# A change to a kernel

A Trainium2 kernel in Tile. Each change is traced through the code before it is run; then its result is given, and at the end why.

## The reference

~~~python
import numpy as np
import jax
import jax.numpy as jnp
def _softmax(x, axis=-1):
    return jax.nn.softmax(x, axis=axis)
def _gelu(x):
    return jax.nn.gelu(x, approximate=True)
def _silu(x):
    return jax.nn.silu(x)
def _sigmoid(x):
    return jax.nn.sigmoid(x)
def _layernorm(x, axis=-1, eps=1e-5):
    m = jnp.mean(x, axis=axis, keepdims=True)
    v = jnp.var(x, axis=axis, keepdims=True)
    return (x - m) / jnp.sqrt(v + eps)
def _scatter_add(tgt, idx, src, axis=0):
    return tgt.at[idx].add(src)
def _segment_sum(src, seg, n):
    return jax.ops.segment_sum(src, seg, n)
kernel_name = 'mk_adj_preln_d2_adj_256_894209'
def setup_inputs(seed: int = 0):
    np.random.seed(seed)
    _w = jnp.asarray
    def _rec_inputs():
        import jax
        import jax.numpy as jnp
        _gk = jax.random.key(seed)
        x = -0.0002928 + 1 * jax.random.normal(jax.random.fold_in(_gk, 1), (16, 1024, 256), jnp.float32)
        _a = jax.random.bernoulli(jax.random.fold_in(_gk, 2), 0.03125, (16, 1024, 1024))
        _a = jnp.logical_or(_a, jnp.eye(1024, dtype=bool))
        adj = _a.astype(jnp.int32)
        return x, adj
    x, adj = _rec_inputs()
    def _L0_gnn_setup():
        import jax, jax.numpy as jnp
        import numpy as np
        B, N, DIN, DOUT, H = (8, 2048, 256, 256, 8)
        HD = DOUT // H
        SCALE = HD ** (-0.5)
        key = jax.random.key(seed)
        ks = jax.random.split(key, 10)
        x = jax.random.normal(ks[0], (B, N, DIN), dtype=jnp.float32)
        adj = jax.random.randint(ks[1], (B, N, N), 0, 2, dtype=jnp.int32)
        eye = jnp.eye(N, dtype=jnp.int32)
        adj = jnp.maximum(adj, eye[None])
        s_in = (2.0 / DIN) ** 0.5
        s_out = (2.0 / DOUT) ** 0.5
        Wq = jax.random.normal(ks[2], (DOUT, DIN), dtype=jnp.float32) * s_in
        Wk = jax.random.normal(ks[3], (DOUT, DIN), dtype=jnp.float32) * s_in
        Wv = jax.random.normal(ks[4], (DOUT, DIN), dtype=jnp.float32) * s_in
        Wo = jax.random.normal(ks[5], (DOUT, DOUT), dtype=jnp.float32) * s_out
        bq = jnp.zeros((DOUT,), jnp.float32)
        bk = jnp.zeros((DOUT,), jnp.float32)
        bv = jnp.zeros((DOUT,), jnp.float32)
        bo = jnp.zeros((DOUT,), jnp.float32)
        return {'x': x, 'adj': adj, 'Wq': Wq, 'bq': bq, 'Wk': Wk, 'bk': bk, 'Wv': Wv, 'bv': bv, 'Wo': Wo, 'bo': bo}
    _L0_gnn_all = _L0_gnn_setup()
    _L0_gnn_in = {k: v for k, v in _L0_gnn_all.items() if k in ('Wq', 'bq', 'Wk', 'bk', 'Wv', 'bv', 'Wo', 'bo', )}
    del _L0_gnn_all
    def _L1_gnn_setup():
        import jax, jax.numpy as jnp
        import numpy as np
        LEAKY_SLOPE = 0.2
        NEG_INF = -9000000000000000.0
        def _edge_scores(h, a_k):
            e = jnp.einsum('bid,bjd->bij', h * a_k[:, 0], h)
            return jax.nn.leaky_relu(e, negative_slope=LEAKY_SLOPE)
        key = jax.random.key(seed)
        k1, k2, k3, k4, k5, k6 = jax.random.split(key, 6)
        B, N, D = (32, 512, 256)
        hidden = jax.random.normal(k1, (B, N, D), dtype=jnp.float32)
        adj = jax.random.randint(k2, (B, N, N), 0, 5, dtype=jnp.int32)
        a_0 = jax.random.normal(k3, (D, 1), dtype=jnp.float32)
        a_1 = jax.random.normal(k4, (D, 1), dtype=jnp.float32)
        a_2 = jax.random.normal(k5, (D, 1), dtype=jnp.float32)
        a_3 = jax.random.normal(k6, (D, 1), dtype=jnp.float32)
        return {'hidden': hidden, 'adj': adj, 'a_0': a_0, 'a_1': a_1, 'a_2': a_2, 'a_3': a_3}
    _L1_gnn_all = _L1_gnn_setup()
    _L1_gnn_in = {k: v for k, v in _L1_gnn_all.items() if k in ('a_0', 'a_1', 'a_2', 'a_3', )}
    del _L1_gnn_all
    return {
        "x": x,
        "adj": adj,
        "L0_gnn_Wq": _L0_gnn_in["Wq"],
        "L0_gnn_bq": _L0_gnn_in["bq"],
        "L0_gnn_Wk": _L0_gnn_in["Wk"],
        "L0_gnn_bk": _L0_gnn_in["bk"],
        "L0_gnn_Wv": _L0_gnn_in["Wv"],
        "L0_gnn_bv": _L0_gnn_in["bv"],
        "L0_gnn_Wo": _L0_gnn_in["Wo"],
        "L0_gnn_bo": _L0_gnn_in["bo"],
        "L1_gnn_a_0": _L1_gnn_in["a_0"],
        "L1_gnn_a_1": _L1_gnn_in["a_1"],
        "L1_gnn_a_2": _L1_gnn_in["a_2"],
        "L1_gnn_a_3": _L1_gnn_in["a_3"],
    }
def reference(x, adj, L0_gnn_Wq, L0_gnn_bq, L0_gnn_Wk, L0_gnn_bk, L0_gnn_Wv, L0_gnn_bv, L0_gnn_Wo, L0_gnn_bo, L1_gnn_a_0, L1_gnn_a_1, L1_gnn_a_2, L1_gnn_a_3):
    import jax
    import jax.numpy as jnp
    def _L0_gnn_ref(x, adj, Wq, bq, Wk, bk, Wv, bv, Wo, bo):
        import jax, jax.numpy as jnp
        import numpy as np
        B, N, DIN, DOUT, H = (8, 2048, 256, 256, 8)
        HD = DOUT // H
        SCALE = HD ** (-0.5)
        b, n, _ = x.shape
        def proj(W, bias):
            y = jnp.einsum('bnf,of->bno', x, W) + bias
            return y.reshape(b, n, H, HD).transpose(0, 2, 1, 3)
        Q, K, V = (proj(Wq, bq), proj(Wk, bk), proj(Wv, bv))
        scores = jnp.einsum('bhnd,bhmd->bhnm', Q, K) * SCALE
        mask = adj[:, None, :, :] == 0
        scores = jnp.where(mask, -jnp.inf, scores)
        attn = jax.nn.softmax(scores, axis=-1)
        attn = jnp.nan_to_num(attn, nan=0.0)
        out = jnp.einsum('bhnm,bhmd->bhnd', attn, V)
        out = out.transpose(0, 2, 1, 3).reshape(b, n, DOUT)
        return jnp.einsum('bno,po->bnp', out, Wo) + bo
    def _L1_gnn_ref(hidden, adj, a_0, a_1, a_2, a_3):
        import jax, jax.numpy as jnp
        import numpy as np
        LEAKY_SLOPE = 0.2
        NEG_INF = -9000000000000000.0
        def _edge_scores(h, a_k):
            e = jnp.einsum('bid,bjd->bij', h * a_k[:, 0], h)
            return jax.nn.leaky_relu(e, negative_slope=LEAKY_SLOPE)
        h = hidden
        e_0 = _edge_scores(h, a_0)
        e_1 = _edge_scores(h, a_1)
        e_2 = _edge_scores(h, a_2)
        e_3 = _edge_scores(h, a_3)
        scores = jnp.where(adj == 1, e_0, NEG_INF)
        scores = jnp.where(adj == 2, e_1, scores)
        scores = jnp.where(adj == 3, e_2, scores)
        scores = jnp.where(adj == 4, e_3, scores)
        alpha = jax.nn.softmax(scores, axis=-1)
        return jnp.einsum('bij,bjd->bid', alpha, h)
    h = jnp.maximum(_layernorm(x, axis=-1), 0.0)
    x = x + _L0_gnn_ref(h, adj, L0_gnn_Wq, L0_gnn_bq, L0_gnn_Wk, L0_gnn_bk, L0_gnn_Wv, L0_gnn_bv, L0_gnn_Wo, L0_gnn_bo)
    h = jnp.maximum(_layernorm(x, axis=-1), 0.0)
    x = x + _L1_gnn_ref(h, adj, L1_gnn_a_0, L1_gnn_a_1, L1_gnn_a_2, L1_gnn_a_3)
    return x
_drawn_inputs = setup_inputs
def setup_inputs(seed=0):
    import zlib
    import numpy as np
    out = dict(_drawn_inputs(seed))
    spreads = {'L0_gnn_bq': (0.0, 0.362),
     'L0_gnn_bk': (0.0, 0.8),
     'L0_gnn_bv': (0.0, 0.1),
     'L0_gnn_bo': (0.0, 0.1)}
    factors = {}
    for name, (base, spread) in spreads.items():
        noise = np.random.default_rng([zlib.crc32(name.encode()), seed]).standard_normal(out[name].shape)
        drawn = base * np.exp(spread * noise) if base else spread * noise
        out[name] = jnp.asarray(drawn.astype(out[name].dtype))
    for name, factor in factors.items():
        out[name] = (out[name] * factor).astype(out[name].dtype)
    return out
~~~

## The kernel

This version passes the check below. Parts that the changes do not touch are left out, as marked.

~~~python
from contextlib import ExitStack
import concourse.bass as bass
import concourse.tile as tile
from concourse import mybir
from concourse.masks import make_identity
from concourse._compat import with_exitstack
F32 = mybir.dt.float32
F32R = mybir.dt.float32r
BF16 = mybir.dt.bfloat16
I32 = mybir.dt.int32
U16 = mybir.dt.uint16
AF = mybir.ActivationFunctionType
ALU = mybir.AluOpType
AX = mybir.AxisListType
P = 128
HEADS = 8
HD = 32
GROUP = 4
N_KINDS = 4
EPS = 1e-5
# ... lines 21 to 27 stand in the diff
    ctx: ExitStack,
    tc: tile.TileContext,
    x: bass.AP,
    adj: bass.AP,
    wq: bass.AP,
# ... lines 33 to 43 left out
    out: bass.AP,
):
    nc = tc.nc
    B, N, D = x.shape
    NT = N // P
# ... lines 49 to 69 stand in the diff
    with nc.allow_non_contiguous_dma(reason="a few hundred elements, once"):
        nc.sync.dma_start(out=bq_t, in_=bq.rearrange("(c p) -> p c", p=P))
        nc.sync.dma_start(out=bk_t, in_=bk.rearrange("(c p) -> p c", p=P))
        for k, a in enumerate((a_0, a_1, a_2, a_3)):
            nc.sync.dma_start(out=a_t[:, :, k], in_=a.rearrange("(c p) o -> p (c o)", p=P))
    bv_t = const.tile([P, D], F32, name="bv_t")
    bo_t = const.tile([P, D], F32, name="bo_t")
    nc.sync.dma_start(out=bv_t, in_=bv.partition_broadcast(P))
    nc.sync.dma_start(out=bo_t, in_=bo.partition_broadcast(P))
    def transposed_weight(w, name):
        rows = work.tile([P, NC, D], F32, tag="p", name=f"{name}_rows", bufs=4)
        nc.sync.dma_start(out=rows, in_=w.rearrange("(c p) f -> p c f", p=P))
        wt = const.tile([P, NC, D], F32, name=name)
        tr = ps_tr.tile([P, 4, P], F32, tag="tr", name=f"{name}_tr")
# ... lines 84 to 92 left out
    def norm_of(mv, n, tag):
# ... lines 94 to 97 left out
        half = small.tile(shape, F32, tag=f"half{tag}")
# ... lines 99 to 103 left out
        for _ in range(3):
# ... lines 105 to 108 left out
            g.tensor_tensor(r, r, sq, ALU.mult)
        shift = small.tile(shape, F32, tag=f"shift{tag}")
        g.tensor_tensor(shift, mv[:, :, 0], r, ALU.mult)
        g.tensor_scalar(shift, shift, -1.0, None, ALU.mult)
        return r, shift
    def stats_of(xt, mv):
        st = small.tile([P, nc.vector.BN_STATS_DIM], F32, tag="bnst")
        nc.vector.bn_stats(out=st, in_=xt)
        nc.vector.bn_aggr(out=mv, in_=st)
    qds, kds, vs, keysets = {}, {}, {}, {}
    class Piece:
# ... lines 120 to 125 stand in the diff
            if tag == "pT":
                return ptp.tile(shape, dtype, tag=tag, name=tag)
            return work.tile(shape, dtype, tag=tag, name=tag, bufs=4 if tag == "p" else bufs)
        def load(self):
            self.x = self.buffer(0, [P, self.n, D])
            nc.sync.dma_start(
                out=self.x, in_=x[self.b, self.cols, :].rearrange("(t p) d -> p t d", p=P)
            )
        def stats(self):
            mv = small.tile([P, self.n, nc.vector.BN_AGGR_DIM], F32, tag=f"mv0{self.n}")
            for t in range(self.n):
                stats_of(self.x[:, t, :], mv[:, t, :])
            self.norm = norm_of(mv, self.n, f"0{self.n}")
        def normed(self):
            r, shift = self.norm
            self.h = self.buffer(1, [P, self.n, D])
            for t in range(self.n):
                nc.scalar.activation(
                    self.h[:, t, :], self.x[:, t, :], AF.Relu,
                    bias=shift[:, t : t + 1], scale=r[:, t : t + 1],
                )
# ... lines 147 to 170 stand in the diff
                    lhsT=wT[:, fc, oc * P : (oc + 1) * P],
                    rhs=self.hT[:, fc, :],
# ... lines 173 to 183 stand in the diff
                lo, ps, bias[:, oc : oc + 1], hi.bitcast(F32), ALU.add, ALU.subtract
            )
# ... lines 186 to 202 stand in the diff
                        ps,
                        lhsT=self.hT[:, fc, t * P : (t + 1) * P],
                        rhs=wvT[:, fc, :],
                        start=(fc == 0),
                        stop=(fc == NC - 1),
                    )
                if self.n > 1:
                    self.biased(t)
        def biased(self, t=0):
# ... lines 212 to 222 stand in the diff
        def __init__(self, b, t):
            self.b, self.t = b, t
            self.rows = slice(t * P, (t + 1) * P)
            self.probs, self.turned = {}, {}
        def load_queries(self):
            self.qt = work.tile([P, HEADS, P], F32R, tag="qt")
            for twice in range(2):
                nc.sync.dma_start(
                    out=self.qt[twice * 2 * HD : (twice + 1) * 2 * HD].bitcast(F32),
                    in_=qds[self.b].rearrange("c r l d n -> (l d) (c r) n")[:, :, self.rows],
                )
        def load(self):
            self.adj = work.tile([P, N], I32, tag="adj")
            nc.sync.dma_start(out=self.adj, in_=adj[self.b, self.rows, :])
# ... lines 237 to 255 stand in the diff
                cols = slice(nh * HALF, (nh + 1) * HALF)
                nc.tensor.matmul(
                    self.ps[:, cols],
                    lhsT=self.qt[:, h, :],
                    rhs=keysets[self.b][h][:, cols],
# ... lines 261 to 263 left out
        def softmax_max(self, h):
            p = work.tile([P, N], F32, tag="p", bufs=4)
            nmx = small.tile([P, 1], F32, tag="nmx")
            nc.vector.tensor_tensor_reduce(
                out=p, in0=self.ps, in1=self.neg, scale=-SCALE, scalar=FLOOR,
                op0=ALU.add, op1=ALU.min, accum_out=nmx,
            )
            self.probs[h] = (p, nmx)
        def softmax_exp(self, h):
            p, nmx = self.probs[h]
            nc.scalar.activation(p, p, AF.Exp, bias=nmx, scale=-1.0, accum_out=self.sums[:, h : h + 1])
        def turn(self, h, half):
# ... lines 276 to 318 stand in the diff
            stats_of(self.x1, mv[:, 0, :])
            self.norm = norm_of(mv, 1, "1")
            if self.t == 0:
# ... lines 322 to 336 stand in the diff
            jj = half * 4 + j
            nc.tensor.transpose(tr[:, j, :], p[:, jj * P : (jj + 1) * P], ident)
        copy(pT[:, half * 4 : half * 4 + 4, :], tr)
    class Edges:
        def __init__(self, b, t):
            self.b, self.t = b, t
            self.rows = slice(t * P, (t + 1) * P)
        def load(self):
# ... lines 345 to 352 stand in the diff
                    self.ha[:, c], h1Ts[self.b][:, c, self.rows], a_t[:, c, 0:1], 0.0, ALU.mult, ALU.add
# ... lines 354 to 360 stand in the diff
                self.e = ps_e.tile([P, N], F32, tag="e", name="e")
            for c in range(NC):
                nc.tensor.matmul(
                    self.e[:, cols],
                    lhsT=self.ha[:, c, :],
                    rhs=h1Ts[self.b][:, c, cols],
                    start=(c == 0),
                    stop=(c == NC - 1),
                )
        def softmax_max(self):
            self.sel = work.tile([P, N], F32, tag="sel", bufs=1)
            top = small.tile([P, 1], F32, tag="top")
            nc.vector.tensor_tensor_reduce(
                out=self.sel, in0=self.e, in1=self.neg, scale=-1.0, scalar=3e38,
                op0=ALU.add, op1=ALU.min, accum_out=top,
            )
            self.nmx = small.tile([P, 1], F32, tag="nmx1")
            nc.vector.scalar_tensor_tensor(self.nmx, top, SLOPE, top, ALU.mult, ALU.min)
            nc.vector.scalar_tensor_tensor(self.sel, self.sel, SLOPE, self.sel, ALU.mult, ALU.min)
        def softmax_exp(self):
            self.total = small.tile([P, 1], F32, tag="total")
            nc.scalar.activation(
                self.sel, self.sel, AF.Exp, bias=self.nmx, scale=-1.0, accum_out=self.total
# ... lines 384 to 393 stand in the diff
            for j in range(half * NT // 2, (half + 1) * NT // 2):
                nc.tensor.matmul(
                    self.o, lhsT=self.pT[:, j, :], rhs=h1s[self.b][:, j, :],
                    start=(j == 0), stop=(j == NT - 1),
                )
        def store(self):
            rec = small.tile([P, 1], F32, tag="rec1")
            nc.vector.reciprocal(rec, self.total)
            ot = work.tile([P, D], F32, tag="ot")
            nc.vector.scalar_tensor_tensor(ot, self.o, rec, self.x1, ALU.mult, ALU.add)
            nc.sync.dma_start(out=out[self.b, self.rows, :], in_=ot)
    def layer_1_of_kinds(b):
        h1 = graph.tile([P, NT, D], F32, tag="h1", name=f"h1g_{b}")
        h1T = graph.tile([P, NC, N], F32, tag="h1T", name=f"h1Tg_{b}")
        for t in range(NT):
            rows = slice(t * P, (t + 1) * P)
            xt = work.tile([P, D], F32, tag="x1")
            nc.sync.dma_start(out=xt, in_=x1ds[b][rows, :])
            mv = small.tile([P, 1, nc.vector.BN_AGGR_DIM], F32, tag="mv1")
# ... lines 413 to 419 stand in the diff
        for t in range(NT):
            rows = slice(t * P, (t + 1) * P)
            at = work.tile([P, N], I32, tag="adj")
# ... lines 423 to 429 stand in the diff
            for k in range(N_KINDS):
                ha = work.tile([P, NC, P], F32, tag="ha")
                for c in range(NC):
                    nc.gpsimd.tensor_scalar(
                        ha[:, c], h1T[:, c, rows], a_t[:, c, k : k + 1], 0.0, ALU.mult, ALU.add
                    )
                is_k = work.tile([P, N], U16, tag="neg")
                nc.vector.tensor_scalar(is_k, code, float(k + 1), None, ALU.is_equal)
                e = ps_e.tile([P, N], F32, tag="e", name="eg")
                for nh in range(N // HALF):
                    cols = slice(nh * HALF, (nh + 1) * HALF)
                    for c in range(NC):
                        nc.tensor.matmul(
                            e[:, cols], lhsT=ha[:, c, :], rhs=h1T[:, c, cols],
                            start=(c == 0), stop=(c == NC - 1),
                        )
                nc.vector.copy_predicated(sel, is_k, e)
            nc.vector.scalar_tensor_tensor(sel, sel, SLOPE, sel, ALU.mult, ALU.max)
            nmx = small.tile([P, 1], F32, tag="nmx1")
            nc.vector.tensor_reduce(nmx, sel, AX.X, ALU.max, negate=True)
            total = small.tile([P, 1], F32, tag="total")
            nc.scalar.activation(sel, sel, AF.Exp, bias=nmx, scale=1.0, accum_out=total)
# ... lines 452 to 458 stand in the diff
            nc.vector.reciprocal(rec, total)
            ot = work.tile([P, D], F32, tag="ot")
            nc.vector.scalar_tensor_tensor(ot, o, rec, xt, ALU.mult, ALU.add)
            nc.sync.dma_start(out=out[b, rows, :], in_=ot)
    def attend_of(s):
        return Attend(*divmod(s, NT)) if 0 <= s < B * NT else None
    def edges_of(s):
        s -= LAG
        return Edges(*divmod(s, NT)) if 0 <= s < B * NT else None
    def piece_of(s):
        s += LEAD
        return Piece(*divmod(s, NT)) if s < B * NT else None
    with tc.manual_schedule():
        first = [Piece(0, 0, 4), Piece(0, 4, 4)]
        piece_was = Piece(1, 0)
        for piece in (*first, piece_was):
            piece.load()
        for piece in (*first, piece_was):
            piece.stats()
            piece.normed()
        for piece in first:
            piece.turn()
        for piece in first:
# ... lines 482 to 504 stand in the diff
                ending, eh = (now, h - 1) if h >= 1 else (was, HEADS - 1)
                turning, th = (now, h - 2) if h >= 2 else (was, HEADS + h - 2)
                if now:
# ... lines 508 to 616 stand in the diff
            skip_runtime_bounds_check_because="the result of a comparison is 0 or 1",
        )
    with tc.If(found(B) > 0):
        for b in range(B):
            with tc.If(found(b) > 0):
                layer_1_of_kinds(b)
_INS = [
    "x", "adj",
# ... lines 625 to 627 left out
def kernel(**inputs):
# ... lines 629 to 633 left out
    for name in _INS:
        a = np.ascontiguousarray(inputs[name])
        arrays[f"in_{name}"] = a
        args.append(nc.dram_tensor(f"in_{name}", a.shape, mybir.dt.from_np(a.dtype), kind="ExternalInput").ap())
    shape = inputs["x"].shape
    args.append(nc.dram_tensor("out_0", shape, F32, kind="ExternalOutput").ap())
# ... lines 640 to 643 left out
~~~

## The check

Each version is built for the chip and then run in the instruction-level simulator with its race detector on. The run must end, and the outputs must be finite and agree with the reference within bounds. A version can fail by a data race, a semaphore race, a deadlock, NaN or inf, wrong values, a read of memory that it has not written, or a refusal by the build. The simulator fills memory that was never written with NaN and refuses most reads of bytes that still belong to an earlier tile. Tile gives a tile its slot at its first write; tiles of one tag take their slots in the order in which the code first writes them, while other ready work may be reordered; a deadlock over slots is found when the kernel is built.

## Change 1, to the kernel above

~~~diff
--- before.py
+++ after.py
@@ -21,7 +21,7 @@
 SLOPE = 0.2
 NEG_INF = -9000000000000000.0
 MASKED = -1e30
-KIND = 1
+BY_BLOCKS = (0, 2, 4, 6)
 FLOOR = 1e28
 @with_exitstack
 def gnn_kernel(
@@ -49,21 +49,29 @@
     NC = D // P
     SCALE = HD ** (-0.5)
     HALF = 512
+    NB = P // HD
     LAG = NT + 1
     LEAD = NT + 1
     const = ctx.enter_context(tc.tile_pool(name="const", bufs=1))
     graph = ctx.enter_context(tc.tile_pool(name="graph", bufs=2))
     keys = ctx.enter_context(tc.tile_pool(name="keys", bufs=1))
     work = ctx.enter_context(tc.tile_pool(name="work", bufs=2))
-    ptp = ctx.enter_context(tc.tile_pool(name="ptp", bufs=5))
+    ptp = ctx.enter_context(tc.tile_pool(name="ptp", bufs=8))
     dram = ctx.enter_context(tc.tile_pool(name="dram", bufs=2, space=bass.MemoryType.DRAM))
     small = ctx.enter_context(tc.tile_pool(name="small", bufs=4))
     ps_s = ctx.enter_context(tc.tile_pool(name="ps_s", bufs=1, space=bass.MemoryType.PSUM))
     ps_e = ctx.enter_context(tc.tile_pool(name="ps_e", bufs=1, space=bass.MemoryType.PSUM))
     ps_tr = ctx.enter_context(tc.tile_pool(name="ps_tr", bufs=2, space=bass.MemoryType.PSUM))
     ps_acc = ctx.enter_context(tc.tile_pool(name="ps_acc", bufs=2, space=bass.MemoryType.PSUM))
+    banks = [ps_acc.tile([P, 2, D], F32, tag=f"acc{i}", name=f"acc{i}", bufs=1) for i in range(2)]
+    places = [banks[i % 2][:, i // 2, :] for i in range(4)]
+    def place(width):
+        places.append(places.pop(0))
+        return places[-1][:, :width]
     ident = const.tile([P, P], F32, name="ident")
     make_identity(nc, ident)
+    less_half = const.tile([P, 1], F32, name="less_half")
+    nc.vector.memset(less_half, -0.5)
     bq_t = const.tile([P, NC], F32, name="bq_t")
     bk_t = const.tile([P, NC], F32, name="bk_t")
     a_t = const.tile([P, NC, N_KINDS], F32, name="a_t")
@@ -120,6 +128,7 @@
         def __init__(self, b, first, n=1):
             self.b, self.first, self.n = b, first, n
             self.cols = slice(first * P, (first + n) * P)
+            self.projected, self.halved = [], []
             self.tags = ("xin", "h0", "hT", "hi", "lo") if n == 1 else ("adj", "pT", "qt", "p", "p")
         def buffer(self, i, shape, dtype=F32, bufs=2):
             tag = self.tags[i]
@@ -147,24 +156,30 @@
         def turn(self):
             self.hT = self.buffer(2, [P, NC, self.n * P])
             for c in range(NC):
-                if c == 0 or self.n > 1:
-                    tr = ps_acc.tile([P, NC if self.n == 1 else self.n, P], F32, tag="acc", name="trn0")
+                if self.n > 1:
+                    tr = ps_tr.tile([P, self.n, P], F32, tag="tr", name="trn0")
+                elif c == 0:
+                    tr = place(NC * P).rearrange("p (c n) -> p c n", c=NC)
                 for t in range(self.n):
                     nc.tensor.transpose(
                         tr[:, c if self.n == 1 else t, :], self.h[:, t, c * P : (c + 1) * P], ident
                     )
                 if self.n > 1:
                     nc.scalar.copy(self.hT[:, c, :], tr.rearrange("p t n -> p (t n)"))
-            if self.n == 1:
-                nc.scalar.copy(self.hT, tr)
+            self.h_ps = tr
+        def turned(self):
+            nc.scalar.copy(self.hT, self.h_ps)
         def project(self, which, oc):
             wT, bias = ((wkT, bk_t), (wqT, bq_t))[which]
             b, w = self.b, self.n * P
             if b not in kds:
-                kds[b] = dram.tile([NC, GROUP, 2, 2, HD, N], F32, tag="kd", name=f"kd_{b}")
+                kds[b] = dram.tile([NC, GROUP, 2, HD, N], F32, tag="kd", name=f"kd_{b}")
             if b not in qds and which == 1:
                 qds[b] = dram.tile([NC, GROUP, 2, HD, N], F32, tag="qd", name=f"qd_{b}")
-            ps = ps_acc.tile([P, w], F32, tag="acc", name="proj")
+            if self.n > 1:
+                ps = ps_tr.tile([P, w], F32, tag="tr", name="proj")
+            else:
+                ps = place(w)
             for fc in range(NC):
                 nc.tensor.matmul(
                     ps,
@@ -173,11 +188,14 @@
                     start=(fc == 0),
                     stop=(fc == NC - 1),
                 )
-            hi = self.buffer(3, [P, w], F32R, 4)
+            self.projected.append((which, oc, ps, bias))
+        def high(self):
+            which, oc, ps, bias = self.projected.pop(0)
+            hi = self.buffer(3, [P, self.n * P], F32R, 4)
             nc.scalar.activation(hi, ps, AF.Identity, bias=bias[:, oc : oc + 1])
-            self.projected = (which, oc, ps, bias, hi)
+            self.halved.append((which, oc, ps, bias, hi))
         def split(self):
-            which, oc, ps, bias, hi = self.projected
+            which, oc, ps, bias, hi = self.halved.pop(0)
             b, w = self.b, self.n * P
             lo = self.buffer(4, [P, w], F32R, 4)
             nc.vector.scalar_tensor_tensor(
@@ -186,17 +204,14 @@
             for part, src in enumerate((hi, lo)):
                 rows = src.bitcast(F32)
                 queue = nc.scalar if self.n > 1 and part == 1 else nc.sync
-                if which == 0:
-                    for twice in range(2):
-                        queue.dma_start(out=kds[b][oc, :, part, twice, :, self.cols], in_=rows)
-                else:
-                    queue.dma_start(out=qds[b][oc, :, part, :, self.cols], in_=rows)
+                halves = (kds, qds)[which][b]
+                queue.dma_start(out=halves[oc, :, part, :, self.cols], in_=rows)
         def values(self):
             b = self.b
             if b not in vs:
                 vs[b] = graph.tile([P, NT, D], F32, tag="v", name=f"v_{b}")
             for t in range(self.n):
-                ps = ps_acc.tile([P, D], F32, tag="acc", name="vproj")
+                ps = place(D)
                 self.vproj = ps
                 for fc in range(NC):
                     nc.tensor.matmul(
@@ -212,11 +227,26 @@
             nc.vector.tensor_tensor(vs[self.b][:, self.first + t, :], self.vproj, bv_t, ALU.add)
     def load_key(b, h):
         kt = keys.tile([P, N], F32R, tag=f"k{h}", name=f"k{h}_{b}")
-        nc.sync.dma_start(
-            out=kt.bitcast(F32),
-            in_=kds[b][h // GROUP, h % GROUP].rearrange("l w d n -> (l w d) n"),
+        halves = kds[b][h // GROUP, h % GROUP]
+        for part in range(2):
+            nc.sync.dma_start(
+                out=kt[part * 2 * HD : (part + 1) * 2 * HD].bitcast(F32),
+                in_=halves[part].unsqueeze(0).to_broadcast([2, HD, N]),
+            )
+        keysets.setdefault(b, {})[h] = kt
+    def blocks_of(p, inner="q"):
+        blocks = work.tile([P, NB, NT * HD], F32, tag="blocks")
+        order = "p b (j q) -> p b j q" if inner == "q" else "p b (q j) -> p b j q"
+        nc.vector.transpose(
+            blocks.rearrange(order, j=NT), p.rearrange("p (j k b) -> p b j k", j=NT, b=NB)
         )
-        keysets.setdefault(b, {})[h] = kt
+        return blocks
+    def placed(blocks, pT):
+        for a in range(NB):
+            nc.sync.dma_start(
+                out=pT[:, a * NT * HD : (a + 1) * NT * HD], in_=blocks[a * HD : (a + 1) * HD]
+            )
+        return pT
     h1s, h1Ts, x1ds = {}, {}, {}
     kinds_seen = const.tile([P, B * NT], F32, name="kinds_seen")
     class Attend:
@@ -237,19 +267,16 @@
             self.xb = work.tile([P, D], F32, tag="xb")
             nc.sync.dma_start(out=self.xb, in_=x[self.b, self.rows, :])
         def mask(self):
-            code = work.tile([P, N], BF16, tag="code0", bufs=1)
-            nc.gpsimd.tensor_scalar(code, self.adj, 5.0, -1.0, ALU.min, ALU.max)
+            self.neg = work.tile([P, N], BF16, tag="neg")
+            nc.gpsimd.tensor_scalar(self.neg, self.adj, 0.0, MASKED, ALU.is_equal, ALU.mult)
             nc.gpsimd.tensor_tensor(self.xb, self.xb, bo_t, ALU.add)
-            self.code = code
+            self.sums = small.tile([P, HEADS], F32, tag="sums")
         def flag(self):
-            return kinds_seen[:, self.b * NT + self.t : self.b * NT + self.t + 1]
-        def mask_scores(self):
-            code = self.code
-            nc.vector.tensor_reduce(self.flag(), code, AX.X, ALU.max)
-            self.neg = work.tile([P, N], BF16, tag="neg")
-            nc.vector.tensor_scalar(self.neg, code, 0.0, MASKED, ALU.is_equal, ALU.mult)
-            self.sums = small.tile([P, HEADS], F32, tag="sums")
-            self.oT = work.tile([P, NC, P], F32, tag="oT")
+            i = self.b * NT + self.t
+            nc.scalar.activation(
+                self.adj.bitcast(F32), self.adj, AF.Square, bias=less_half,
+                accum_out=kinds_seen[:, i : i + 1],
+            )
         def scores(self, h):
             self.ps = ps_s.tile([P, N], F32, tag="s", name="s")
             for nh in range(N // HALF):
@@ -276,43 +303,49 @@
             if half == 0:
                 self.turned[h] = ptp.tile([P, NT, P], F32, tag="pT", name="pT")
             turn_half(self.probs[h][0], self.turned[h], half)
-        def reciprocals(self, g):
-            rec = small.tile([P, GROUP], F32, tag="rec")
-            nc.vector.tensor_scalar(rec, self.sums[:, g * GROUP : (g + 1) * GROUP], 1e-30, None, ALU.max)
+        def turn_blocks(self, h):
+            self.blocks = blocks_of(self.probs[h][0])
+        def place_blocks(self, h):
+            pT = placed(self.blocks, ptp.tile([P, N], F32, tag="pT", name="pT"))
+            self.turned[h] = pT.rearrange("p (a j q) -> p j a q", a=NB, j=NT)
+        def reciprocals(self):
+            rec = small.tile([P, HEADS], F32, tag="rec")
+            nc.vector.tensor_scalar(rec, self.sums, 1e-30, None, ALU.max)
             nc.vector.reciprocal(rec, rec)
-            self.wide = work.tile([P, GROUP, HD], F32, tag="wide", bufs=1)
-            nc.vector.tensor_copy(self.wide, rec.unsqueeze(2).to_broadcast([P, GROUP, HD]))
+            self.wide = work.tile([P, HEADS, HD], F32, tag="wide", bufs=1)
+            nc.gpsimd.tensor_copy(self.wide, rec.unsqueeze(2).to_broadcast([P, HEADS, HD]))
         def turn_reciprocals(self):
-            wide = self.wide
-            tr = ps_acc.tile([P, P], F32, tag="acc", name="trr")
-            nc.tensor.transpose(tr, wide.rearrange("p g d -> p (g d)"), ident)
-            self.recT = work.tile([P, P], F32, tag="recT", bufs=1)
-            nc.scalar.copy(self.recT, tr)
-        def combine(self, g):
-            heads = range(g * GROUP, (g + 1) * GROUP)
-            self.o = ps_acc.tile([P, P], F32, tag="acc", name="o")
-            for j in range(NT):
-                for h in heads:
-                    r = slice((h % GROUP) * HD, (h % GROUP + 1) * HD)
-                    nc.tensor.matmul(
-                        self.o[r, :],
-                        lhsT=vs[self.b][:, j, h * HD : (h + 1) * HD],
-                        rhs=self.turned[h][:, j, :],
-                        start=(j == 0),
-                        stop=(j == NT - 1),
-                    )
-        def combined(self, g):
-            nc.vector.tensor_tensor(self.oT[:, g, :], self.o, self.recT, ALU.mult)
+            self.rec_ps = place(NC * P).rearrange("p (c n) -> p c n", c=NC)
+            for g in range(NC):
+                heads = self.wide[:, g * GROUP : (g + 1) * GROUP, :]
+                nc.tensor.transpose(self.rec_ps[:, g, :], heads.rearrange("p g d -> p (g d)"), ident)
+        def turned_reciprocals(self):
+            self.recT = work.tile([P, NC, P], F32, tag="recT", bufs=1)
+            nc.scalar.copy(self.recT, self.rec_ps)
+        def combine(self):
+            self.o = place(NC * P).rearrange("p (c n) -> p c n", c=NC)
+            for g in range(NC):
+                for j in range(NT):
+                    for r in range(GROUP):
+                        h = g * GROUP + r
+                        pT = self.turned[h]
+                        nc.tensor.matmul(
+                            self.o[r * HD : (r + 1) * HD, g, :],
+                            lhsT=vs[self.b][:, j, h * HD : (h + 1) * HD],
+                            rhs=pT[:, j],
+                            start=(j == 0),
+                            stop=(j == NT - 1),
+                        )
+        def combined(self):
+            self.oT = work.tile([P, NC, P], F32, tag="oT")
+            nc.vector.tensor_tensor(self.oT, self.o, self.recT, ALU.mult)
         def output(self):
-            self.y = ps_acc.tile([P, D], F32, tag="acc", name="y")
+            self.y = place(D)
             for g in range(NC):
                 nc.tensor.matmul(
                     self.y, lhsT=self.oT[:, g, :], rhs=woT[:, g, :], start=(g == 0), stop=(g == NC - 1)
                 )
         def residual(self):
-            if self.t == 0:
-                h1s[self.b] = graph.tile([P, NT, D], F32, tag="h1", name=f"h1_{self.b}")
-                h1Ts[self.b] = graph.tile([P, NC, N], F32, tag="h1T", name=f"h1T_{self.b}")
             self.x1 = work.tile([P, D], F32, tag="x1")
             nc.vector.tensor_tensor(self.x1, self.y, self.xb, ALU.add)
             mv = small.tile([P, 1, nc.vector.BN_AGGR_DIM], F32, tag="mv1")
@@ -322,15 +355,20 @@
                 x1ds[self.b] = dram.tile([N, D], F32, tag=f"x1d{self.b}", name=f"x1d_{self.b}", bufs=1)
             nc.sync.dma_start(out=x1ds[self.b][self.rows, :], in_=self.x1)
         def normed(self):
+            if self.t == 0:
+                h1s[self.b] = graph.tile([P, NT, D], F32, tag="h1", name=f"h1_{self.b}")
+                h1Ts[self.b] = graph.tile([P, NC, N], F32, tag="h1T", name=f"h1T_{self.b}")
             r, shift = self.norm
             nc.scalar.activation(
                 h1s[self.b][:, self.t, :], self.x1, AF.Relu, bias=shift[:, 0:1], scale=r[:, 0:1]
             )
         def turn_normed(self):
-            tr = ps_acc.tile([P, NC, P], F32, tag="acc", name="trn")
+            tr = place(NC * P).rearrange("p (c n) -> p c n", c=NC)
             for c in range(NC):
                 nc.tensor.transpose(tr[:, c, :], h1s[self.b][:, self.t, c * P : (c + 1) * P], ident)
-            nc.scalar.copy(h1Ts[self.b][:, :, self.rows], tr)
+            self.h1_ps = tr
+        def turned_normed(self):
+            nc.scalar.copy(h1Ts[self.b][:, :, self.rows], self.h1_ps)
     def turn_half(p, pT, half, copy=nc.scalar.copy):
         tr = ps_tr.tile([P, 4, P], F32, tag="tr", name="trp")
         for j in range(4):
@@ -345,8 +383,6 @@
             self.adj = work.tile([P, N], I32, tag="adj")
             nc.sync.dma_start(out=self.adj, in_=adj[self.b, self.rows, :])
         def prepare(self):
-            self.code = work.tile([P, N], BF16, tag="code1", bufs=1)
-            nc.gpsimd.tensor_scalar(self.code, self.adj, 5.0, 0.0, ALU.min, ALU.max)
             self.ha = work.tile([P, NC, P], F32, tag="ha")
             for c in range(NC):
                 nc.gpsimd.tensor_scalar(
@@ -354,7 +390,7 @@
                 )
         def mask(self):
             self.neg = work.tile([P, N], BF16, tag="neg1", bufs=1)
-            nc.vector.tensor_scalar(self.neg, self.code, float(KIND), MASKED, ALU.not_equal, ALU.mult)
+            nc.gpsimd.tensor_scalar(self.neg, self.adj, 0.0, MASKED, ALU.is_equal, ALU.mult)
         def score(self, nh):
             cols = slice(nh * HALF, (nh + 1) * HALF)
             if nh == 0:
@@ -384,10 +420,11 @@
             )
             self.x1 = work.tile([P, D], F32, tag="x1b")
             nc.sync.dma_start(out=self.x1, in_=x1ds[self.b][self.rows, :])
-        def turn(self, half):
-            if half == 0:
-                self.pT = ptp.tile([P, NT, P], F32, tag="pT1", name="pT1", bufs=1)
-            turn_half(self.sel, self.pT, half, nc.vector.tensor_copy)
+        def turn_blocks(self):
+            self.blocks = blocks_of(self.sel, "j")
+        def place_blocks(self):
+            pT = placed(self.blocks, ptp.tile([P, N], F32, tag="pT1", name="pT1", bufs=1))
+            self.pT = pT.rearrange("p (n j) -> p j n", j=NT)
         def gather(self, half):
             if half == 0:
                 self.o = ps_e.tile([P, D], F32, tag="e", name="o1")
@@ -413,7 +450,7 @@
             stats_of(xt, mv[:, 0, :])
             r, shift = norm_of(mv, 1, "1")
             nc.scalar.activation(h1[:, t, :], xt, AF.Relu, bias=shift[:, 0:1], scale=r[:, 0:1])
-            tr = ps_acc.tile([P, NC, P], F32, tag="acc", name="trn")
+            tr = place(NC * P).rearrange("p (c n) -> p c n", c=NC)
             for c in range(NC):
                 nc.tensor.transpose(tr[:, c, :], h1[:, t, c * P : (c + 1) * P], ident)
             nc.scalar.copy(h1T[:, :, rows], tr)
@@ -423,7 +460,7 @@
             nc.sync.dma_start(out=at, in_=adj[b, rows, :])
             xt = work.tile([P, D], F32, tag="x1b")
             nc.sync.dma_start(out=xt, in_=x1ds[b][rows, :])
-            code = work.tile([P, N], BF16, tag="code1", bufs=1)
+            code = work.tile([P, N], BF16, tag="neg1", bufs=1)
             nc.gpsimd.tensor_scalar(code, at, 5.0, 0.0, ALU.min, ALU.max)
             sel = work.tile([P, N], F32, tag="sel", bufs=1)
             nc.vector.memset(sel, NEG_INF)
@@ -452,7 +489,7 @@
             pT = ptp.tile([P, NT, P], F32, tag="pT1", name="pT1g", bufs=1)
             for half in range(2):
                 turn_half(sel, pT, half)
-            o = ps_acc.tile([P, D], F32, tag="acc", name="og")
+            o = place(D)
             for j in range(NT):
                 nc.tensor.matmul(o, lhsT=pT[:, j, :], rhs=h1[:, j, :], start=(j == 0), stop=(j == NT - 1))
             rec = small.tile([P, 1], F32, tag="rec1")
@@ -482,23 +519,23 @@
             for which in range(2):
                 for oc in range(NC):
                     piece.project(which, oc)
+                    piece.high()
                     piece.split()
         for piece in first:
             piece.values()
-        now, edge, piece = attend_of(0), None, piece_of(0)
+        now, edge, edge_was, piece = attend_of(0), None, None, piece_of(0)
         now.load_queries()
         for h in range(HEADS):
             load_key(0, h)
         now.load()
         now.mask()
-        now.mask_scores()
         piece.load()
         piece_was.turn()
+        piece_was.turned()
         for oc in range(NC):
             piece_was.project(0, oc)
-            piece_was.split()
         was = None
-        for s in range(B * NT + LAG):
+        for s in range(B * NT + LAG + 1):
             b, t = divmod(s, NT)
             nxt, edge_nxt, piece_nxt = attend_of(s + 1), edges_of(s + 1), piece_of(s + 1)
             for h in range(HEADS):
@@ -508,109 +545,123 @@
                     now.scores(h)
                     if t == NT - 1 and b + 1 < B:
                         load_key(b + 1, h)
-                if h == 0 and piece_was and s > 0:
+                if h == 0 and piece_was:
+                    piece_was.high()
+                    piece_was.high()
                     piece_was.split()
-                if h in (1, 2) and piece_was:
+                if h == 1 and piece_was:
                     piece_was.split()
-                if h == 4 and piece_was:
+                if h == 1 and was:
+                    was.reciprocals()
+                if h == 3 and was:
+                    was.combined()
+                if h in (5, 6) and piece_was:
+                    piece_was.split()
+                if h == 6 and piece_was:
                     piece_was.biased()
-                if h == 6 and piece:
-                    piece.split()
-                if h == 1 and was:
-                    was.reciprocals(1)
-                if h == 3 and was:
-                    was.combined(1)
-                if h == 5 and now:
-                    now.reciprocals(0)
-                if h == 7 and now:
-                    now.combined(0)
+                if h == 7 and edge_was:
+                    edge_was.store()
                 if now:
                     now.softmax_max(h)
                 if ending:
                     ending.softmax_exp(eh)
-                if turning:
+                if turning and th in BY_BLOCKS:
+                    turning.turn_blocks(th)
+                elif turning:
                     turning.turn(th, 0)
-                if h < 2 and edge:
-                    edge.score(h)
-                if h == 2 and was:
-                    was.turn_reciprocals()
-                if h == 3 and was:
-                    was.output()
-                if h == 4 and edge:
-                    edge.turn(0)
-                if h == 5 and edge:
-                    edge.gather(0)
-                if h == 6 and now:
-                    now.turn_reciprocals()
-                if h == 7 and edge:
-                    edge.gather(1)
-                if turning:
                     turning.turn(th, 1)
-                if h < 2 and piece_was:
-                    piece_was.project(1, h)
-                if h == 2 and was:
-                    was.combine(1)
-                if h == 3 and piece_was:
-                    piece_was.values()
-                if h == 4 and edge:
-                    edge.turn(1)
-                if h == 4 and piece:
-                    piece.turn()
-                if h == 5 and piece:
-                    piece.project(0, 0)
-                if h == 6 and now:
-                    now.combine(0)
-                if h == 7 and was:
-                    was.turn_normed()
-                if h == 7 and piece:
-                    piece.project(0, 1)
-                if h == 0 and piece:
-                    piece.stats()
-                if h == 2 and edge:
-                    edge.softmax_max()
-                if h == 2 and piece:
-                    piece.normed()
-                if h == 3 and edge:
-                    edge.softmax_exp()
-                if h == 3 and was:
-                    was.residual()
-                if h == 6 and was:
-                    was.normed()
-                if h == 7 and edge:
-                    edge.store()
+                if h == 0:
+                    if edge:
+                        edge.score(0)
+                    if turning:
+                        turning.place_blocks(th)
                 if h == 1:
+                    if edge:
+                        edge.score(1)
+                    if piece:
+                        piece.stats()
                     if edge_nxt:
                         edge_nxt.load()
+                if h == 2:
+                    if was:
+                        was.turn_reciprocals()
+                        was.turned_reciprocals()
+                        was.combine()
+                    if edge:
+                        edge.softmax_max()
+                    if now:
+                        now.flag()
+                    if turning:
+                        turning.place_blocks(th)
+                if h == 3:
+                    if was:
+                        was.output()
+                        was.residual()
+                    if piece:
+                        piece.normed()
+                    if edge_nxt:
+                        edge_nxt.prepare()
+                        edge_nxt.mask()
                     if nxt:
                         nxt.load()
-                if h == 2:
+                if h == 4:
+                    if edge_was:
+                        edge_was.gather(0)
+                    if piece_was:
+                        piece_was.project(1, 0)
+                    if edge:
+                        edge.softmax_exp()
+                    if piece_was:
+                        piece_was.high()
+                    if turning:
+                        turning.place_blocks(th)
+                    if nxt:
+                        nxt.load_queries()
+                if h == 5:
+                    if piece_was:
+                        piece_was.project(1, 1)
+                        piece_was.high()
+                        piece_was.values()
+                    if nxt:
+                        nxt.mask()
                     if piece_nxt:
                         piece_nxt.load()
-                    if edge_nxt:
-                        edge_nxt.prepare()
-                if h == 4:
-                    if edge_nxt:
-                        edge_nxt.mask()
-                    if nxt:
-                        nxt.mask()
-                if h == 5 and nxt:
-                    nxt.load_queries()
-                if h == 6 and nxt:
-                    nxt.mask_scores()
+                if h == 6:
+                    if piece:
+                        piece.turn()
+                        piece.turned()
+                    if edge_was:
+                        edge_was.gather(1)
+                    if was:
+                        was.normed()
+                    if turning:
+                        turning.place_blocks(th)
+                if h == 7:
+                    if piece:
+                        piece.project(0, 0)
+                        piece.project(0, 1)
+                    if was:
+                        was.turn_normed()
+                        was.turned_normed()
+                    if edge:
+                        edge.turn_blocks()
+                        edge.place_blocks()
             was, now = now, nxt
-            edge = edge_nxt
+            edge_was, edge = edge, edge_nxt
             piece_was, piece = piece, piece_nxt
         seen = small.tile([P, B], F32, tag="seen", bufs=1)
         nc.vector.tensor_reduce(seen, kinds_seen.rearrange("p (b t) -> p b t", t=NT), AX.X, ALU.max)
-        seen_d = dram.tile([P, B], F32, tag="seen_d", name="seen_d", bufs=1)
-        nc.sync.dma_start(out=seen_d, in_=seen)
-        row = small.tile([1, P, B], F32, tag="row", bufs=1)
-        nc.sync.dma_start(out=row, in_=seen_d.rearrange("p b -> (p b)").unsqueeze(0))
+        turned = ps_tr.tile([B, P], F32, tag="tr", name="seenT")
+        nc.tensor.transpose(turned, seen, ident)
+        most = small.tile([B, 1], F32, tag="most", bufs=1)
+        nc.vector.tensor_reduce(most, turned, AX.X, ALU.max)
+        row = ps_tr.tile([1, B], F32, tag="tr", name="row")
+        nc.tensor.transpose(row, most, ident[:B, :B])
         top = small.tile([1, B + 1], F32, tag="tops", bufs=1)
-        nc.vector.tensor_reduce(top[:, :B], row.rearrange("o p b -> o b p"), AX.X, ALU.max)
+        nc.vector.tensor_copy(top[:, :B], row)
         nc.vector.tensor_reduce(top[:, B : B + 1], top[:, :B], AX.X, ALU.max)
         other = small.tile([1, B + 1], I32, tag="other", bufs=1)
-        nc.vector.tensor_scalar(other, top, KIND + 0.5, None, ALU.is_gt)
+        nc.vector.tensor_scalar(other, top, N / 4 + 1.0, None, ALU.is_gt)
     def found(i):
         return nc.values_load(
             other[0:1, i : i + 1], min_val=0, max_val=1,
~~~

### Trace

1. The hunks in order.
- Constants: `KIND` goes; `BY_BLOCKS = (0, 2, 4, 6)` and `less_half` arrive; `ptp` goes from 5 to 8 bufs.
- PSUM: `acc0` and `acc1` are permanent banks, cut into four 1 KiB `places`.
- Piece: `turn`/`turned`, `project`/`high`/`split` with queues `projected` and `halved`; `kds` loses its duplicate axis.
- `load_key`: two broadcast DMAs; `blocks_of`/`placed` transpose on VectorE and move by DMA.
- Attend: `mask`, `flag`, reciprocals and `combine` for all heads at once.
- Edges: mask on GpSimd, block transpose, gather one step later.
- Main loop: new order, one more trip. Tail: PE transposes and a new threshold.

2. PSUM banks. `ps_s` holds [P, 1024] F32, 2 banks; `ps_e` 2; `ps_tr` 2 slots of 2 KiB, 2; `acc0` and `acc1`, 2. The total is 8, which fits.

3. Is a place overwritten before its last read? In a steady step the `place` calls run: reciprocals (h2), combine (h2), output (h3), project(1,0) (h4), project(1,1) and values (h5), piece.turn (h6), project(0,0), project(0,1) and turn_normed (h7). A place returns after four calls. project(0,0) is last read by `split` at the next h0, and its place is retaken by `combine` at h2. project(1,0) is read by `split` at the top of h5, and its place is retaken by project(0,0) at h7. values is read by `biased` at the top of h6; its place is retaken by turn_normed at h7. All reads come first.

4. Does `start=True` in the other half of a bank harm a group? By the Trainium skill's PSUM page, it clears bits for the whole bank in the written quadrants, but no data. Every group ends before the next place is used. In `combine`, the four open groups have r = 0..3, four separate quadrants, and g = 0 finishes over j before g = 1 starts. No partial sum is lost.

5. SBUF total, from tags visible: const about 11.2 KiB, graph 3 x 8 x 2 = 48, keys 32, ptp 8 x 4 + 4 = 36. Work: p 16, xin/h0/hT/hi/lo 10, qt 8, adj 8, xb 2, neg 4, blocks 8, wide 1, recT 1, oT 2, x1 2, sel 4, x1b 2, ot 2, ha 2, neg1 2, giving 74. Sum 201.2 KiB or 206,029 bytes; about 26 small tags of 4 x 32 B add 3,328, giving 209,357 bytes against about 212,800 usable. Some small tags are in left-out lines, but about 3,400 bytes would need about 27 more of them. It fits.

6. Block transpose indexing. With key = j*128 + k*4 + b, `blocks[a*32+k, b, j, q]` = p[a*32+q, key]. `placed` sends [32, 4, 256] into [128, 256], so partition k*4+b receives the row; this is the key inside tile j. `pT.rearrange("p (a j q) -> p j a q")` yields queries a*32+q. The Edges form orders q before j, so `"p (n j) -> p j n"` agrees with it.

7. pT ring of 8. At s+1, h2, `was.combine()` precedes `place_blocks(0)`, the first write of the ninth tile. Heads 6 and 7 are turned at h0 and h1, before combine. The two `first` tiles of that tag are consumed before the loop. No slot cycle appears.

8. ps_e and graph rings. `edge.score` writes e at h0 and h1, `softmax_max` reads at h2, o1 starts at h4, `store` reads at the top of h7, and the next e comes after it. For h1, the third graph is first written in `was.normed()` at s=17, h6, after `edge_was.gather(1)` of the same h. These close.

9. Mask and flag. `flag` sums (adj-0.5)^2: 256 for zeros and ones, at least 258 when a 2 occurs; the threshold is 257. adj is overwritten by `flag` at h2, after `mask` read it at the previous h5. The values fit the comparison.

10. Is K in DRAM complete when `load_key(b + 1, h)` reads it? `LEAD` = 9, so piece_of(s) is index s+9. At s=7 `piece_was` is piece_of(6), index 15, that is (1, 7), columns 896 to 1023 of batch 1. Its K projections are issued at s=6, h7 (`piece.project(0, 0)`, `piece.project(0, 1)`), and its DMA writes to `kds[1]` come from `split`, at s=7.

11. The order in s=7, h=0 is `now.scores(h)`; `if t == NT - 1 and b + 1 < B: load_key(b + 1, h)`; only then `if h == 0 and piece_was:` with `high()`, `high()`, `split()`. t is 7 and b is 0, so `load_key(1, 0)` is traced first. It reads `kds[1][0, 0]`, both parts, all N columns. Columns 0 to 895 were written by pieces 8 to 14 in s=0..6. Columns 896 to 1023 have no writer yet.

12. Does the old order cover this? There project(0,0) ran at h5 with `piece.split()` at h6 of s=6, so oc=0 was in DRAM before s=7; only oc=1 was split at s=7, h0, and heads 4 to 7 load at h4 or later. The new queue moved oc=0 into s=7, h0, behind the head 0 load. `load_key(1, 1)` at h1 follows that split, and oc=1 is split at h1 before head 4, so only head 0 is hit.

13. Can dependencies save it? Tile orders a read against writes traced before it. Here the write is later, so it is made to wait for the read. `kd_1` is the second tile of its DRAM tag, and nobody wrote its bytes before. The 128 columns of `k0_1` are thus unwritten bytes, used by scores at s=8, h0.

14. Remaining places. Query rows loaded at h4 belong to index s+1, split eight steps earlier. `vs` for batch 2 is first written at s=8, h5, after the last combine of batch 0 at h2. Nothing more is found.

15. Weighing. The read at s=7 is certain on every schedule, because program order fixes it. It is a read of never-written DRAM; a NaN in the scores would be its consequence. The forecast is a read of unwritten memory, with NaN as the nearest alternative label.

Verdict before the run: it reads memory that it has not written, or goes out of bounds (chance of passing: 4 in 100).

### Result

The version produced NaN or inf.

~~~text
NonfiniteError: kd_1_440 has 8192 nan elements, 12.5%
~~~

## Trying a fix

Steps 10 to 13 found this. `kd_1` in the message is `kds[1]`; one broadcast read in `load_key(1, 0)` covers 2 x 32 x 1024 = 65536 elements, and the missing 128 columns give 2 x 32 x 128 = 8192, the 12.5%. The repair must trace that load after the first `split()`.

~~~diff
--- before.py
+++ after.py
@@ -544,10 +544,10 @@
                 if now:
                     now.scores(h)
-                    if t == NT - 1 and b + 1 < B:
-                        load_key(b + 1, h)
                 if h == 0 and piece_was:
                     piece_was.high()
                     piece_was.high()
                     piece_was.split()
+                if now and t == NT - 1 and b + 1 < B:
+                    load_key(b + 1, h)
                 if h == 1 and piece_was:
                     piece_was.split()
~~~

The split of oc=0 at h=0 now precedes the load of head 0, so Tile makes the load wait for the last 128 columns. Heads 1 to 3 need the same split, and heads 4 to 7 need the one at h=1, traced earlier. The load still follows `now.scores(h)`, the last reader of its key slot, and no tile or byte is added. The Edges path and the tail, not known to have run yet, are the remaining risk. Chance of passing: 86 in 100.

The patched version passed the check.

The run confirms that tracing the load after the first `split()` removes the fault, and that the Edges path and the tail then pass the check; the patched version was not run on a chip. The patch cures the fault. Only head 0 needed the move, and its load now waits for the oc=0 K writes of `Piece(1, 7)`, which it reads. At every other head the `if h == 0` block does not run and the splits for h=1, 5 and 6 still stand after the load, so the order of the trace is unchanged there. The printed code shows no other place to mend.

## Why change 1 failed

A read traced before its producer gets no dependency on it: Tile orders a read against the writes that stand before it in the code. The load lines also stood in the kernel before the change. There `piece.project(0, 0)` at h5 and `piece.split()` at h6 of s=6 protected the loads of heads 0 to 3.

A chip would be harmed too: head 0 would use whatever those DRAM bytes held, with nothing making the load wait for the write. Not run.

The trace in hindsight. The cause was forecast right; the run reports it as NaN, found in the DRAM bytes themselves, where step 15 expected a NaN in the scores as "its consequence" and named NaN as the nearest alternative label. Steps 10 to 12 decided it, and their numbers hold.

Step 14 is false in "split eight steps earlier". Index s+1 is `piece_was` at step s-7, so its query halves are split seven steps earlier; the conclusion that they precede the load stands. Step 14 is also false in "`vs` for batch 2 is first written at s=8, h5": `values()` at h5 only calls `graph.tile` and runs the matmuls into `ps`, and for n = 1 the first write is the `tensor_tensor` in `biased()` at the top of h6. That is still after the last combine of batch 0 at h2, so this conclusion stands as well.

Step 5 rested partly on small tags in left-out lines; since this version was built and ran, its space doubt is settled. The failing run did not settle the later place and threshold checks. The patched version passed with those parts unchanged, so no fault in them showed under the check. The trace named no second fault, and none appeared.

To carry over. When a change moves a write later in the code, or a read earlier, recheck that each read is still traced after every write whose bytes it needs. In a software-pipelined kernel, check this at the last piece of a buffer, and for each load separately.
